# A change to a kernel

A Trainium2 kernel in raw Bass. Each change is traced through the code before it is run; then its result is given, and at the end why.

## The kernel

This version passes the check below.

~~~python
from contextlib import ExitStack
import numpy as np
import concourse.bass as bass
from concourse import mybir
F32 = mybir.dt.float32
F32R = mybir.dt.float32r
ALU = mybir.AluOpType
ACT = mybir.ActivationFunctionType
P = 128
EPS = 1e-5
RATE_EPS = 1e-4
DT_MAX = 10.0
GATE_MIN = 0.25
def before(eng, sem, count):
    if not isinstance(count, int) or count > 0:
        eng.wait_ge(sem, count)
def adaln_block(nc, x_tok_d, x_ch_d, w_d, wmod_d, c_d, cols_d, ident_d, out_d):
    NB, T, C = x_tok_d.shape
    CH = C // P
    TT = T // P
    NS = P
    EXP_MAX = float(np.expm1(DT_MAX))
    with ExitStack() as ctx:
        def sb(name, shape, dt=F32):
            return ctx.enter_context(nc.sbuf_tensor(name, shape, dt))
        def sem(name):
            return ctx.enter_context(nc.semaphore(name))
        w_in = sb("w_in", [P, w_d.shape[1]])
        w_early = w_in[:, 0:CH * 3 * C].rearrange("p (c n) -> p c n", c=CH)
        w_late = w_in[:, CH * 3 * C:CH * 7 * C].rearrange("p (c n) -> p c n", c=CH)
        w_y = w_in[:, CH * 7 * C:]
        IN_U, DT_STATE, GATE = 0, C, C + 2 * NS
        MIX_K, MIX_R, MIX_V, OUT = 0, C, 2 * C, 3 * C
        wmod = sb("wmod", [P, CH, 6 * C])
        w_front = sb("w_front", [P, CH, 2 * NS])
        wf_hi = sb("wf_hi", [P, CH, 2 * NS + C], F32R)
        wf_lo = sb("wf_lo", [P, CH, 2 * NS + C], F32R)
        wl_hi = sb("wl_hi", [P, CH, 3 * C], F32R)
        wl_lo = sb("wl_lo", [P, CH, 3 * C], F32R)
        ident = sb("ident", [P, P])
        cols = sb("cols", [P, 8])
        c_sb = sb("c_sb", [P, CH * NB])
        c_silu = sb("c_silu", [P, CH * NB])
        mod = sb("mod", [P, 12, NB])
        gate_abs = sb("gate_abs", [P, CH, NB])
        gate_sgn = sb("gate_sgn", [P, CH, NB])
        rate = sb("rate", [P, 3])
        half_neg = sb("half_neg", [P, TT])
        eps = sb("eps", [P, TT])
        B_DT, A_LOG, D0, MU_R, MU_K = 0, 1, 2, 4, 6
        x_tok = sb("x_tok", [P, 2, TT, C])
        x_ch = sb("x_ch", [P, 2, CH, T])
        x1 = sb("x1", [P, 2, CH, T])
        stats1 = sb("stats1", [P, TT, 6])
        mv1 = sb("mv1", [P, 5, TT])
        rstd1 = sb("rstd1", [P, TT])
        xn1 = sb("xn1", [P, TT, C])
        stats2 = sb("stats2", [P, TT, 6])
        mv2 = sb("mv2", [P, 5, TT])
        rstd2 = sb("rstd2", [P, TT])
        xn2 = sb("xn2", [P, TT, C])
        h = sb("h", [P, 2, CH, T])
        h_hi = sb("h_hi", [P, CH, T], F32R)
        h_lo = sb("h_lo", [P, CH, T], F32R)
        dt_e = sb("dt_e", [P, T])
        dt_l = sb("dt_l", [P, T])
        decay = sb("decay", [P, T])
        drive = sb("drive", [P, T])
        state = sb("state", [P, T])
        silu = sb("silu", [P, CH, T])
        yg = sb("yg", [P, CH, T])
        z = sb("z", [P, CH, T])
        h2 = sb("h2", [P, CH, T + 1])
        h2_diff = sb("h2_diff", [P, CH, T])
        xr = sb("xr", [P, CH, T])
        xr_hi = sb("xr_hi", [P, CH, T], F32R)
        xr_lo = sb("xr_lo", [P, CH, T], F32R)
        xk = sb("xk", [P, CH, T])
        xk_hi = sb("xk_hi", [P, CH, T], F32R)
        xk_lo = sb("xk_lo", [P, CH, T], F32R)
        k_relu = sb("k_relu", [P, CH, T])
        k_act = sb("k_act", [P, CH, T])
        k_hi = sb("k_hi", [P, CH, T], F32R)
        k_lo = sb("k_lo", [P, CH, T], F32R)
        r_tanh = sb("r_tanh", [P, CH, T])
        r_gate = sb("r_gate", [P, CH, T])
        x2 = sb("x2", [P, CH, T])
        rv = sb("rv", [P, CH, T])
        slot = [ctx.enter_context(nc.psum_tensor(f"slot{i}", [P, CH, T], F32)) for i in range(4)]
        ps_front, ps_y = slot[0], slot[0]
        ps_gate, ps_o = slot[1], slot[1]
        ps_h2, ps_k = slot[2], slot[2]
        ps_x1 = slot[2][:].rearrange("p a b -> p (a b)").rearrange("p (t c) -> p t c", t=TT)
        ps_v, ps_h, ps_r = slot[3], slot[3], slot[3]
        s_wl, s_wy = sem("w_late_in"), sem("w_y_in")
        s_w, s_wmod, s_wmod2, s_cols, s_c, s_id = sem("w_in"), sem("wmod_first_in"), sem("wmod_rest_in"), sem("cols_in"), sem("c_in"), sem("ident_in")
        s_xt = [sem("x_tok_in0"), sem("x_tok_in1")]
        s_xc = [sem("x_ch_in0"), sem("x_ch_in1")]
        s_out = [sem("x2_out0"), sem("x2_out1")]
        mod1_ps, mod1_ok = sem("mod1_ps"), sem("mod1_ok")
        csilu_ok, mod_ps, mod_ok, front_ps, front_ok = sem("csilu_ok"), sem("mod_ps"), sem("mod_ok"), sem("front_ps"), sem("front_ok")
        mod_step, rate_step, rate_exp, rate_ln, rate_ok = sem("mod_step"), sem("rate_step"), sem("rate_exp"), sem("rate_ln"), sem("rate_ok")
        wl_hi_ok, wl_lo_ok = sem("wl_hi_ok"), sem("wl_lo_ok")
        wsplit_hi, wsplit_lo, consts_ok = sem("wsplit_hi"), sem("wsplit_lo"), sem("consts_ok")
        t1_ps, dt_ps, b_ps, g_ps, y_ps, o_ps = sem("t1_ps"), sem("dt_ps"), sem("b_ps"), sem("g_ps"), sem("y_ps"), sem("o_ps")
        t2_ps, t3_ps, k_ps, r_ps, v_ps = sem("t2_ps"), sem("t3_ps"), sem("k_ps"), sem("r_ps"), sem("v_ps")
        h_ok, hhi_ok, e_ok, l_ok, decay_ok, h2_ok = sem("h_ok"), sem("hhi_ok"), sem("e_ok"), sem("l_ok"), sem("decay_ok"), sem("h2_ok")
        silu_ok, relu_ok, tanh_ok, rgate_ok = sem("silu_ok"), sem("relu_ok"), sem("tanh_ok"), sem("rgate_ok")
        st1_ok, mv1_ok, xn1_ok, st2_ok, mv2_ok, xn2_ok = sem("st1_ok"), sem("mv1_ok"), sem("xn1_ok"), sem("st2_ok"), sem("mv2_ok"), sem("xn2_ok")
        halves1_ok, spread1_ok, halves2_ok, spread2_ok = sem("halves1_ok"), sem("spread1_ok"), sem("halves2_ok"), sem("spread2_ok")
        clip_ok, drive_ok, state_ok, yg_ok, z_ok, x1_ok = sem("clip_ok"), sem("drive_ok"), sem("state_ok"), sem("yg_ok"), sem("z_ok"), sem("x1_ok")
        xk_ok, xr_ok, rv_ok = sem("xk_ok"), sem("xr_ok"), sem("rv_ok")
        xkhi_ok, xklo_ok = sem("xkhi_ok"), sem("xklo_ok")
        xrhi_ok, xrlo_ok, khi_ok, klo_ok = sem("xrhi_ok"), sem("xrlo_ok"), sem("khi_ok"), sem("klo_ok")
        hlo_ok, diff_ok, kact_ok, x2_ok = sem("hlo_ok"), sem("diff_ok"), sem("kact_ok"), sem("x2_ok")
        var1_ok, rstd1_ok, var2_ok, rstd2_ok = sem("var1_ok"), sem("rstd1_ok"), sem("var2_ok"), sem("rstd2_ok")
        def col(j):
            return cols[:, j:j + 1]
        def mod_at(j, k):
            return mod[:, j, bass.ds(k, 1)]
        def number(m, r):
            return 2 * m + r
        def turn(m, r):
            return m + r // 2 + 1
        def schedule(eng, iteration):
            for k in range(3):
                iteration(0, k)
            with eng.Fori(1, NB // 2 - 2) as m:
                for r in (1, 2):
                    iteration(m, r)
            for k in range(NB - 3, NB + 2):
                iteration(0, k)
        def only(m, r, k):
            return isinstance(m, int) and 2 * m + r == k
        def runs(m, r, first, last):
            return not isinstance(m, int) or first <= 2 * m + r <= last
        block = ctx.enter_context(nc.Block())
        @block.sync
        def _(sp):
            sp.dma_start(x_tok[:, 0], x_tok_d[0].rearrange("(t p) c -> p t c", p=P)).then_inc(s_xt[0], 16)
            sp.dma_start(w_in[:, 0:CH * 3 * C], w_d[:, 0:CH * 3 * C]).then_inc(s_w, 16)
            wmod_cols = wmod_d.rearrange("(c p) n -> p c n", p=P)
            sp.dma_start(wmod[:, :, 0:2 * C], wmod_cols[:, :, 0:2 * C]).then_inc(s_wmod, 16)
            sp.dma_start(w_y, w_d[:, CH * 7 * C:]).then_inc(s_wy, 16)
            sp.dma_start(wmod[:, :, 2 * C:], wmod_cols[:, :, 2 * C:]).then_inc(s_wmod2, 16)
            sp.dma_start(x_tok[:, 1], x_tok_d[1].rearrange("(t p) c -> p t c", p=P)).then_inc(s_xt[1], 16)
            sp.dma_start(w_in[:, CH * 3 * C:CH * 7 * C], w_d[:, CH * 3 * C:CH * 7 * C]).then_inc(s_wl, 16)
            sp.dma_start(x_ch[:, 0], x_ch_d[0].rearrange("(c p) t -> p c t", p=P)).then_inc(s_xc[0], 16)
            def iteration(m, r):
                k = number(m, r)
                if runs(m, r, 0, NB - 3):
                    before(sp, xn1_ok, k + 1)
                    sp.dma_start(x_tok[:, r % 2], x_tok_d[bass.ds(k + 2, 1)].rearrange("b (t p) c -> p (b t) c", p=P)).then_inc(s_xt[r % 2], 16)
                if runs(m, r, 0, NB - 2):
                    q = (r + 1) % 2
                    before(sp, x1_ok, k)
                    sp.dma_start(x_ch[:, q], x_ch_d[bass.ds(k + 1, 1)].rearrange("b (c p) t -> p (b c) t", p=P)).then_inc(s_xc[q], 16)
                if runs(m, r, 2, NB + 1):
                    before(sp, x2_ok, k - 1)
                    sp.dma_start(out_d[bass.ds(k - 2, 1)].rearrange("b (c p) t -> p (b c) t", p=P), x2[:]).then_inc(s_out[r % 2], 16)
            schedule(sp, iteration)
            for q in range(2):
                sp.wait_ge(s_out[q], 16 * (NB // 2))
        @block.tensor
        def _(pe):
            def product(out, w, at, x):
                for d in range(CH):
                    for c in range(CH):
                        last = nc.tensor.matmul(out[:, d, :], w[:, c, at + d * P:at + (d + 1) * P], x[:, c, :],
                                                start=(c == 0), stop=(c == CH - 1))
                return last
            def split_product(outs, w_hi, w_lo, at, x_hi, x_lo, low_there=None, count=0):
                for w, x, first, final in ((w_hi, x_hi, True, False), (w_lo, x_hi, False, False), (w_hi, x_lo, False, True)):
                    if final and low_there is not None:
                        before(pe, low_there, count)
                    for d, out in enumerate(outs):
                        for c in range(CH):
                            last = nc.tensor.matmul(out, w[:, c, at + d * P:at + (d + 1) * P], x[:, c, :],
                                                    start=(first and c == 0), stop=(final and c == CH - 1))
                return last
            def modulation(first, n, out):
                for j in range(n):
                    for c in range(CH):
                        last = nc.tensor.matmul(out[:, j * NB:(j + 1) * NB], wmod[:, c, (first + j) * P:(first + j + 1) * P],
                                                c_silu[:, c * NB:(c + 1) * NB], start=(c == 0), stop=(c == CH - 1))
                return last
            pe.wait_ge(s_w, 16)
            for a in range(CH):
                for c in range(CH):
                    last = nc.tensor.matmul(slot[1][:, a, 0:2 * NS], w_early[:, c, IN_U + a * P:IN_U + (a + 1) * P], w_early[:, c, DT_STATE:DT_STATE + 2 * NS],
                                            start=(c == 0), stop=(c == CH - 1))
            last.then_inc(front_ps, 1)
            def to_channels(out, x):
                for c in range(CH):
                    for t in range(TT):
                        last = nc.tensor.transpose(out[:, c, t * P:(t + 1) * P], x[:, t, c * P:(c + 1) * P], ident[:])
                return last
            pe.wait_ge(s_id, 16)
            pe.wait_ge(xn1_ok, 1)
            to_channels(ps_h, xn1).then_inc(t1_ps, 1)
            pe.wait_ge(s_wmod, 16)
            pe.wait_ge(csilu_ok, 1)
            modulation(0, 4, slot[2][:, 0, :]).then_inc(mod1_ps, 1)
            def iteration(m, r):
                k = number(m, r)
                if runs(m, r, 0, NB - 1):
                    if only(m, r, 0):
                        pe.wait_ge(wsplit_lo, 2)
                    before(pe, hhi_ok, k + 1)
                    before(pe, yg_ok, k)
                    split_product([ps_front[:, 0, :]], wf_hi, wf_lo, 0, h_hi, h_lo, hlo_ok, k + 1).then_inc(dt_ps, 1)
                    split_product([ps_front[:, 1, :]], wf_hi, wf_lo, NS, h_hi, h_lo).then_inc(b_ps, 1)
                    before(pe, x1_ok, k)
                    split_product([ps_gate[:, d, :] for d in range(CH)], wf_hi, wf_lo, 2 * NS, h_hi, h_lo).then_inc(g_ps, 1)
                    if only(m, r, 0):
                        pe.wait_ge(s_wmod2, 16)
                        modulation(4, 8, slot[2][:, 1, :]).then_inc(mod_ps, 1)
                        pe.wait_ge(xn1_ok, 2)
                        pe.wait_ge(h_ok, 1)
                        to_channels(ps_h, xn1).then_inc(t1_ps, 1)
                        pe.wait_ge(s_wy, 16)
                    before(pe, state_ok, k + 1)
                    for d in range(CH):
                        last = nc.tensor.matmul(ps_y[:, d, :], w_y[:, d * P:(d + 1) * P], state[:], start=True, stop=True)
                    last.then_inc(y_ps, 1)
                if runs(m, r, 1, NB - 1):
                    before(pe, xn2_ok, k)
                    to_channels(ps_h2, xn2).then_inc(t3_ps, 1)
                if runs(m, r, 2, NB + 1):
                    before(pe, khi_ok, k - 1)
                    before(pe, tanh_ok, k - 1)
                    if runs(m, r, 2, NB):
                        split_product([ps_v[:, d, :] for d in range(CH)], wl_hi, wl_lo, MIX_V, k_hi, k_lo, klo_ok, k - 1).then_inc(v_ps, 1)
                    else:
                        product(ps_v, w_late, MIX_V, k_act).then_inc(v_ps, 1)
                if only(m, r, NB):
                    before(pe, xn2_ok, k)
                    to_channels(ps_h2, xn2).then_inc(t3_ps, 1)
                    before(pe, xk_ok, k)
                    product(ps_k, w_late, MIX_K, xk).then_inc(k_ps, 1)
                    before(pe, xr_ok, k)
                    before(pe, rv_ok, k - 1)
                    product(ps_r, w_late, MIX_R, xr).then_inc(r_ps, 1)
                if runs(m, r, 0, NB - 1):
                    if only(m, r, 0):
                        pe.wait_ge(s_wl, 16)
                    before(pe, z_ok, k + 1)
                    before(pe, silu_ok, k + 1)
                    product(ps_o, w_late, OUT, z).then_inc(o_ps, 1)
                if runs(m, r, 1, NB - 2):
                    before(pe, xn1_ok, k + 2)
                    before(pe, h_ok, k + 1)
                    before(pe, rv_ok, k - 1)
                    to_channels(ps_h, xn1).then_inc(t1_ps, 1)
                if runs(m, r, 1, NB - 1):
                    if only(m, r, 1):
                        pe.wait_ge(wl_lo_ok, 1)
                    before(pe, xkhi_ok, k)
                    split_product([ps_k[:, d, :] for d in range(CH)], wl_hi, wl_lo, MIX_K, xk_hi, xk_lo, xklo_ok, k).then_inc(k_ps, 1)
                if runs(m, r, 1, NB - 1):
                    before(pe, xrhi_ok, k)
                    before(pe, rv_ok, k - 1)
                    if runs(m, r, 1, NB - 2):
                        before(pe, h_ok, k + 2)
                    split_product([ps_r[:, d, :] for d in range(CH)], wl_hi, wl_lo, MIX_R, xr_hi, xr_lo, xrlo_ok, k).then_inc(r_ps, 1)
                if runs(m, r, 0, NB - 1):
                    before(pe, x1_ok, k + 1)
                    before(pe, relu_ok, k)
                    if only(m, r, 0):
                        pe.wait_ge(mod_ok, 1)
                    for t in range(TT):
                        for c in range(CH):
                            last = nc.tensor.transpose(ps_x1[:, t, c * P:(c + 1) * P], x1[:, r % 2, c, t * P:(t + 1) * P], ident[:])
                    last.then_inc(t2_ps, 1)
            schedule(pe, iteration)
        @block.scalar
        def _(act):
            act.dma_start(c_sb[:], c_d).then_inc(s_c, 16)
            act.dma_start(cols[:], cols_d).then_inc(s_cols, 16)
            act.dma_start(ident[:], ident_d).then_inc(s_id, 16)
            act.wait_ge(s_c, 16)
            nc.scalar.activation(c_silu[:], c_sb[:], ACT.Silu).then_inc(csilu_ok, 1)
            nc.scalar.preload_act_table_set("natural_log_exp_and_others")
            act.wait_ge(rate_step, 2)
            nc.scalar.activation(rate[:, 1:2], rate[:, 0:1], ACT.Exp, scale=-1.0).then_inc(rate_exp, 1)
            act.wait_ge(rate_exp, 1)
            nc.scalar.activation(rate[:, 2:3], rate[:, 1:2], ACT.Ln, bias=1.0).then_inc(rate_ln, 1)
            def h_evac(k, q):
                before(act, t1_ps, k + 1)
                before(act, z_ok, k - 1)
                for c in range(CH):
                    last = nc.scalar.activation(h[:, q, c, :], ps_h[:, c, :], ACT.Identity, bias=mod_at(c, k), scale=mod_at(2 + c, k))
                last.then_inc(h_ok, 1)
                before(act, h_ok, k + 1)
                before(act, g_ps, k)
                nc.scalar.copy(h_hi[:], h[:, q]).then_inc(hhi_ok, 1)
            act.wait_ge(mod1_ok, 1)
            h_evac(0, 0)
            def high_part(hi, x, there, used, done, k):
                before(act, there, k + 1)
                before(act, used, k)
                nc.scalar.copy(hi[:], x[:]).then_inc(done, 1)
            def iteration(m, r):
                k = number(m, r)
                if runs(m, r, 0, NB - 1):
                    nc.scalar.preload_act_table_set("natural_log_exp_and_others")
                    before(act, dt_ps, k + 1)
                    nc.scalar.activation(dt_e[:], ps_front[:, 0, :], ACT.Exp, bias=col(B_DT)).then_inc(e_ok, 1)
                    before(act, clip_ok, k + 1)
                    nc.scalar.activation(dt_l[:], dt_e[:], ACT.Ln, bias=1.0).then_inc(l_ok, 1)
                    before(act, l_ok, k + 1)
                    before(act, state_ok, k)
                    if only(m, r, 0):
                        act.wait_ge(rate_ok, 1)
                    nc.scalar.activation(decay[:], dt_l[:], ACT.Exp, scale=rate[:, 0:1]).then_inc(decay_ok, 1)
                nc.scalar.preload_act_table_set("silu_and_others")
                if runs(m, r, 0, NB - 1):
                    before(act, g_ps, k + 1)
                    before(act, yg_ok, k)
                    nc.scalar.activation(silu[:], ps_gate[:], ACT.Silu).then_inc(silu_ok, 1)
                if only(m, r, 0):
                    act.wait_ge(s_wl, 16)
                    nc.scalar.copy(wl_hi[:], w_late[:, :, 0:OUT]).then_inc(wl_hi_ok, 1)
                if runs(m, r, 2, NB + 1):
                    before(act, r_ps, k - 1)
                    nc.scalar.activation(r_tanh[:], ps_r[:], ACT.Tanh, scale=0.5).then_inc(tanh_ok, 1)
                    before(act, tanh_ok, k - 1)
                    before(act, rv_ok, k - 2)
                    for c in range(CH):
                        last = nc.scalar.activation(r_gate[:, c, :], r_tanh[:, c, :], ACT.Identity, bias=mod_at(10 + c, k - 2), scale=mod_at(10 + c, k - 2))
                    last.then_inc(rgate_ok, 1)
                if only(m, r, 1):
                    act.wait_ge(mod_ok, 1)
                if runs(m, r, 1, NB):
                    before(act, t3_ps, k)
                    before(act, xr_ok, k - 1)
                    for c in range(CH):
                        last = nc.scalar.activation(h2[:, c, 1:T + 1], ps_h2[:, c, :], ACT.Identity, bias=mod_at(6 + c, k - 1), scale=mod_at(8 + c, k - 1))
                    last.then_inc(h2_ok, 1)
                if runs(m, r, 1, NB - 1):
                    high_part(xk_hi, xk, xk_ok, k_ps, xkhi_ok, k - 1)
                    high_part(xr_hi, xr, xr_ok, r_ps, xrhi_ok, k - 1)
                if runs(m, r, 0, NB - 2):
                    h_evac(k + 1, (r + 1) % 2)
                if runs(m, r, 1, NB):
                    before(act, k_ps, k)
                    nc.scalar.activation(k_relu[:], ps_k[:], ACT.Relu).then_inc(relu_ok, 1)
                    before(act, relu_ok, k)
                    before(act, v_ps, k - 1)
                    before(act, klo_ok, k - 1)
                    if runs(m, r, 1, NB - 1):
                        nc.scalar.activation(k_hi[:], k_relu[:], ACT.Square)
                    nc.scalar.activation(k_act[:], k_relu[:], ACT.Square).then_inc(khi_ok, 1)
            schedule(act, iteration)
        @block.vector
        def _(dve):
            steps = [0]
            def chained(sem_, ins, count=None):
                steps[0] += 1
                ins.then_inc(sem_, 1)
                dve.wait_ge(sem_, steps[0])
            def statistics(x, st, st_ok):
                for t in range(TT):
                    last = nc.vector.bn_stats(st[:, t, :], x[:, t, :])
                last.then_inc(st_ok, 1)
            def mean_variance(st, mv, st_ok, halves_ok, spread_ok, mv_ok, k):
                before(dve, st_ok, k + 1)
                nc.vector.tensor_tensor(mv[:, 2, :], st[:, :, 1], st[:, :, 4], ALU.subtract)
                nc.vector.tensor_tensor(mv[:, 3, :], st[:, :, 2], st[:, :, 5], ALU.add).then_inc(halves_ok, 1)
                before(dve, halves_ok, k + 1)
                nc.vector.scalar_tensor_tensor(mv[:, 0, :], mv[:, 2, :], -0.5, st[:, :, 1], ALU.mult, ALU.add)
                nc.vector.scalar_tensor_tensor(mv[:, 4, :], mv[:, 2, :], 0.25, mv[:, 2, :], ALU.mult, ALU.mult).then_inc(spread_ok, 1)
                before(dve, spread_ok, k + 1)
                nc.vector.scalar_tensor_tensor(mv[:, 1, :], mv[:, 3, :], 1.0 / C, mv[:, 4, :], ALU.mult, ALU.add).then_inc(mv_ok, 1)
            def normalise(xn, x, mv, rstd, done):
                for t in range(TT):
                    last = nc.vector.tensor_scalar(xn[:, t, :], x[:, t, :], mv[:, 0, t:t + 1], rstd[:, t:t + 1], ALU.subtract, ALU.mult)
                last.then_inc(done, 1)
            def ln1_stats(k, q, n):
                before(dve, s_xt[q], 16 * n)
                statistics(x_tok[:, q], stats1, st1_ok)
                mean_variance(stats1, mv1, st1_ok, halves1_ok, spread1_ok, mv1_ok, k)
            def ln1_apply(k, q):
                before(dve, rstd1_ok, k + 1)
                before(dve, t1_ps, k)
                normalise(xn1, x_tok[:, q], mv1, rstd1, xn1_ok)
            nc.vector.memset(half_neg[:], -0.5)
            nc.vector.memset(eps[:], EPS)
            nc.vector.memset(h2[:, :, 0:1], 0.0).then_inc(consts_ok, 1)
            ln1_stats(0, 0, 1)
            dve.wait_ge(s_cols, 16)
            nc.vector.tensor_scalar(rate[:, 1:2], col(A_LOG), -1.0, None, ALU.mult).then_inc(rate_step, 1)
            dve.wait_ge(rate_step, 1)
            nc.vector.tensor_tensor(rate[:, 0:1], rate[:, 1:2], col(A_LOG), ALU.max).then_inc(rate_step, 1)
            ln1_apply(0, 0)
            dve.wait_ge(front_ps, 1)
            nc.vector.tensor_copy(w_front[:], slot[1][:, :, 0:2 * NS]).then_inc(front_ok, 1)
            dve.wait_ge(front_ok, 1)
            nc.vector.tensor_copy(wf_hi[:, :, 0:2 * NS], w_front[:])
            nc.vector.tensor_copy(wf_hi[:, :, 2 * NS:], w_early[:, :, GATE:GATE + C]).then_inc(wsplit_hi, 1)
            dve.wait_ge(wsplit_hi, 1)
            nc.vector.tensor_tensor(wf_lo[:, :, 0:2 * NS], w_front[:], wf_hi[:, :, 0:2 * NS].bitcast(F32), ALU.subtract).then_inc(wsplit_lo, 1)
            nc.vector.tensor_tensor(wf_lo[:, :, 2 * NS:], w_early[:, :, GATE:GATE + C], wf_hi[:, :, 2 * NS:].bitcast(F32), ALU.subtract).then_inc(wsplit_lo, 1)
            dve.wait_ge(mod1_ps, 1)
            chained(mod_step, nc.vector.tensor_copy(mod[:, 0:4, :], slot[2][:, 0, 0:4 * NB].rearrange("p (j b) -> p j b", b=NB)))
            nc.vector.tensor_scalar(mod[:, 2:4, :], mod[:, 2:4, :], 1.0, None, ALU.add).then_inc(mod1_ok, 1)
            dve.wait_ge(rate_ln, 1)
            nc.vector.tensor_scalar(rate[:, 0:1], col(A_LOG), 0.0, RATE_EPS, ALU.max, ALU.add).then_inc(rate_step, 1)
            dve.wait_ge(rate_step, 3)
            nc.vector.tensor_tensor(rate[:, 0:1], rate[:, 0:1], rate[:, 2:3], ALU.add).then_inc(rate_step, 1)
            dve.wait_ge(rate_step, 4)
            nc.vector.tensor_scalar(rate[:, 0:1], rate[:, 0:1], -1.0, None, ALU.mult).then_inc(rate_ok, 1)
            ln1_stats(1, 1, 1)
            def rest_of_modulation():
                dve.wait_ge(mod_ps, 1)
                chained(mod_step, nc.vector.tensor_copy(mod[:, 4:12, :], slot[2][:, 1, 0:8 * NB].rearrange("p (j b) -> p j b", b=NB)))
                chained(mod_step, nc.vector.tensor_scalar(mod[:, 8:10, :], mod[:, 8:10, :], 1.0, None, ALU.add))
                for j, scale in ((4, 1.0), (10, 0.5)):
                    g = mod[:, j:j + CH, :]
                    chained(mod_step, nc.vector.tensor_scalar(gate_abs[:], g, -1.0, None, ALU.mult))
                    chained(mod_step, nc.vector.tensor_tensor(gate_abs[:], gate_abs[:], g, ALU.max))
                    chained(mod_step, nc.vector.tensor_scalar(gate_abs[:], gate_abs[:], GATE_MIN, scale, ALU.max, ALU.mult))
                    chained(mod_step, nc.vector.tensor_scalar(gate_sgn[:], g, 0.0, 2.0, ALU.is_ge, ALU.mult))
                    chained(mod_step, nc.vector.tensor_scalar(gate_sgn[:], gate_sgn[:], -1.0, None, ALU.add))
                    chained(mod_step, nc.vector.tensor_tensor(g, gate_sgn[:], gate_abs[:], ALU.mult))
                nc.vector.sem_inc(mod_ok, 1)
            def low_part(lo, x, hi, there, used, done, k):
                before(dve, there, k + 1)
                before(dve, used, k)
                nc.vector.tensor_tensor(lo[:], x[:], hi[:].bitcast(F32), ALU.subtract).then_inc(done, 1)
            def mix(out, mu, done):
                for c in range(CH):
                    last = nc.vector.scalar_tensor_tensor(out[:, c, :], h2_diff[:, c, :], col(mu + c), h2[:, c, 0:T], ALU.mult, ALU.add)
                last.then_inc(done, 1)
            def iteration(m, r):
                k = number(m, r)
                p = r % 2
                front, middle, tail = runs(m, r, 0, NB - 1), runs(m, r, 1, NB), runs(m, r, 2, NB + 1)
                if middle:
                    before(dve, t2_ps, k)
                    statistics(ps_x1, stats2, st2_ok)
                if front:
                    before(dve, e_ok, k + 1)
                    nc.vector.tensor_scalar(dt_e[:], dt_e[:], EXP_MAX, None, ALU.min).then_inc(clip_ok, 1)
                if middle:
                    mean_variance(stats2, mv2, st2_ok, halves2_ok, spread2_ok, mv2_ok, k - 1)
                if front:
                    before(dve, decay_ok, k + 1)
                    before(dve, b_ps, k + 1)
                    nc.vector.scalar_tensor_tensor(drive[:], decay[:], 1.0, ps_front[:, 1, :], ALU.subtract, ALU.mult).then_inc(drive_ok, 1)
                    before(dve, drive_ok, k + 1)
                    before(dve, y_ps, k)
                    nc.vector.tensor_tensor_scan(state[:], decay[:], drive[:], 0.0, ALU.mult, ALU.subtract).then_inc(state_ok, 1)
                if only(m, r, 0):
                    ln1_apply(1, 1)
                if middle:
                    before(dve, rstd2_ok, k)
                    before(dve, t3_ps, k - 1)
                    normalise(xn2, ps_x1, mv2, rstd2, xn2_ok)
                if front:
                    before(dve, y_ps, k + 1)
                    before(dve, silu_ok, k + 1)
                    nc.vector.tensor_tensor(yg[:], silu[:], ps_y[:], ALU.mult).then_inc(yg_ok, 1)
                    before(dve, yg_ok, k + 1)
                    before(dve, o_ps, k)
                    before(dve, h_ok, k + 1)
                    for c in range(CH):
                        last = nc.vector.scalar_tensor_tensor(z[:, c, :], h[:, p, c, :], col(D0 + c), yg[:, c, :], ALU.mult, ALU.add)
                    last.then_inc(z_ok, 1)
                if only(m, r, 0):
                    rest_of_modulation()
                if runs(m, r, 1, NB - 2):
                    ln1_apply(k + 1, (r + 1) % 2)
                if tail:
                    before(dve, v_ps, k - 1)
                    before(dve, rgate_ok, k - 1)
                    before(dve, x2_ok, k - 2)
                    nc.vector.tensor_tensor(rv[:], r_gate[:], ps_v[:], ALU.mult).then_inc(rv_ok, 1)
                    if only(m, r, NB + 1):
                        before(dve, rv_ok, k - 1)
                        before(dve, s_out[(r + 1) % 2], 16 * turn(m, r - 3))
                        nc.vector.tensor_tensor(x2[:], x1[:, p], rv[:], ALU.add).then_inc(x2_ok, 1)
                if middle:
                    if only(m, r, NB):
                        before(dve, h2_ok, k)
                        nc.vector.tensor_tensor(h2_diff[:], h2[:, :, 1:T + 1], h2[:, :, 0:T], ALU.subtract).then_inc(diff_ok, 1)
                    before(dve, diff_ok, k)
                    before(dve, xkhi_ok, k - 1)
                    mix(xk, MU_K, xk_ok)
                if middle:
                    before(dve, xrlo_ok, k - 1)
                    mix(xr, MU_R, xr_ok)
                    if runs(m, r, 1, NB - 1):
                        low_part(xk_lo, xk, xk_hi, xkhi_ok, k_ps, xklo_ok, k - 1)
                if front:
                    before(dve, o_ps, k + 1)
                    before(dve, s_xc[p], 16 * turn(m, r))
                    before(dve, x2_ok, k - 1)
                    for c in range(CH):
                        last = nc.vector.scalar_tensor_tensor(x1[:, p, c, :], ps_o[:, c, :], mod_at(4 + c, k), x_ch[:, p, c, :], ALU.mult, ALU.add)
                    last.then_inc(x1_ok, 1)
                if runs(m, r, 0, NB - 3):
                    ln1_stats(k + 2, p, turn(m, r + 2))
            schedule(dve, iteration)
        @block.gpsimd
        def _(pool):
            def inv_std(mv, rstd, mv_ok, var_ok, rstd_ok, k):
                before(pool, mv_ok, k + 1)
                nc.gpsimd.tensor_tensor(rstd[:], mv[:, 1, :], eps[:], ALU.add).then_inc(var_ok, 1)
                before(pool, var_ok, k + 1)
                nc.gpsimd.tensor_tensor(rstd[:], rstd[:], half_neg[:], ALU.pow).then_inc(rstd_ok, 1)
            def low_part(lo, x, hi, there, used, done, k):
                before(pool, there, k + 1)
                before(pool, used, k)
                nc.gpsimd.tensor_tensor(lo[:], x, hi[:].bitcast(F32), ALU.subtract).then_inc(done, 1)
            pool.wait_ge(consts_ok, 1)
            inv_std(mv1, rstd1, mv1_ok, var1_ok, rstd1_ok, 0)
            low_part(h_lo, h[:, 0], h_hi, hhi_ok, g_ps, hlo_ok, 0)
            def iteration(m, r):
                k = number(m, r)
                p = r % 2
                if runs(m, r, 0, NB - 2):
                    inv_std(mv1, rstd1, mv1_ok, var1_ok, rstd1_ok, k + 1)
                if runs(m, r, 1, NB):
                    inv_std(mv2, rstd2, mv2_ok, var2_ok, rstd2_ok, k - 1)
                if runs(m, r, 1, NB - 1):
                    before(pool, h2_ok, k)
                    before(pool, xr_ok, k - 1)
                    nc.gpsimd.tensor_tensor(h2_diff[:], h2[:, :, 1:T + 1], h2[:, :, 0:T], ALU.subtract).then_inc(diff_ok, 1)
                if runs(m, r, 2, NB):
                    before(pool, rv_ok, k - 1)
                    before(pool, s_out[(r + 1) % 2], 16 * turn(m, r - 3))
                    nc.gpsimd.tensor_tensor(x2[:], x1[:, p], rv[:], ALU.add).then_inc(x2_ok, 1)
                if runs(m, r, 1, NB - 1):
                    low_part(xr_lo, xr[:], xr_hi, xrhi_ok, r_ps, xrlo_ok, k - 1)
                if runs(m, r, 0, NB - 2):
                    low_part(h_lo, h[:, (r + 1) % 2], h_hi, hhi_ok, g_ps, hlo_ok, k + 1)
                if only(m, r, 0):
                    pool.wait_ge(wl_hi_ok, 1)
                    nc.gpsimd.tensor_tensor(wl_lo[:], w_late[:, :, 0:OUT], wl_hi[:].bitcast(F32), ALU.subtract).then_inc(wl_lo_ok, 1)
                if runs(m, r, 1, NB - 1):
                    low_part(k_lo, k_act[:], k_hi, khi_ok, v_ps, klo_ok, k - 1)
            schedule(pool, iteration)
def kernel(**inputs):
    import concourse.bacc as bacc
    from concourse.bass_utils import run_bass_kernel_spmd
    a = {name.replace("L0_", "").replace("attn_", "").replace("ffn_", ""): np.asarray(v) for name, v in inputs.items()}
    C = a["x"].shape[2]
    def halves(w):
        return w.reshape(-1, P, w.shape[1]).transpose(1, 0, 2).reshape(P, -1)
    x = np.ascontiguousarray(a["x"])
    arrays = {
        "x_tok": x,
        "x_ch": np.ascontiguousarray(x.transpose(0, 2, 1)),
        "weights": np.ascontiguousarray(np.concatenate([
            halves(np.concatenate([a["W_in"][:C], a["W_dt"].T, a["W_state"].T, a["W_in"][C:].T], axis=1)),
            halves(np.concatenate([a["W_k"].T, a["W_r"].T, a["W_v"].T, a["W_out"].T], axis=1)),
            halves(a["W_C"].T),
        ], axis=1)),
        "wmod": np.ascontiguousarray(a["wmod"]),
        "c": np.ascontiguousarray(halves(a["c"].T)),
        "cols": np.ascontiguousarray(np.stack([a["b_dt"], a["A_log"], *(v.reshape(-1, P)[i] for v in (a["D"], a["mu_r"], a["mu_k"])
                                                                        for i in range(2))], axis=1)),
        "ident": np.eye(P, dtype=np.float32),
    }
    arrays = {f"{name}_in": v for name, v in arrays.items()}
    nc = bacc.Bacc("TRN2", target_bir_lowering=False, num_devices=1)
    aps = [nc.dram_tensor(name, v.shape, F32, kind="ExternalInput").ap() for name, v in arrays.items()]
    out = nc.dram_tensor("x2_out", arrays["x_ch_in"].shape, F32, kind="ExternalOutput").ap()
    adaln_block(nc, *aps, out)
    got = run_bass_kernel_spmd(nc, [arrays], core_ids=[0]).results[0]["x2_out"]
    return np.ascontiguousarray(got.transpose(0, 2, 1))
~~~

## The check

Each version is built for the chip and then run in the instruction-level simulator with its race detector on. The run must end, and the outputs must be finite and agree with the reference within bounds. A version can fail by a data race, a semaphore race, a deadlock, NaN or inf, wrong values, a read of memory that it has not written, or a refusal by the build. The simulator fills memory that was never written with NaN and refuses most reads of bytes that still belong to an earlier tile.

## Change 1, to the kernel above

~~~diff
--- before.py
+++ after.py
@@ -4,6 +4,7 @@
 from concourse import mybir
 F32 = mybir.dt.float32
 F32R = mybir.dt.float32r
+BF16 = mybir.dt.bfloat16
 ALU = mybir.AluOpType
 ACT = mybir.ActivationFunctionType
 P = 128
@@ -46,6 +47,7 @@
         gate_sgn = sb("gate_sgn", [P, CH, NB])
         rate = sb("rate", [P, 3])
         half_neg = sb("half_neg", [P, TT])
+        zeros = sb("zeros", [P, T], BF16)
         eps = sb("eps", [P, TT])
         B_DT, A_LOG, D0, MU_R, MU_K = 0, 1, 2, 4, 6
         x_tok = sb("x_tok", [P, 2, TT, C])
@@ -112,6 +114,8 @@
         xk_ok, xr_ok, rv_ok = sem("xk_ok"), sem("xr_ok"), sem("rv_ok")
         xkhi_ok, xklo_ok = sem("xkhi_ok"), sem("xklo_ok")
         xrhi_ok, xrlo_ok, khi_ok, klo_ok = sem("xrhi_ok"), sem("xrlo_ok"), sem("khi_ok"), sem("klo_ok")
+        h2_half_ok, xk_half_ok, v_half_ps, rv_half_ok, x2_half_ok = sem("h2_half_ok"), sem("xk_half_ok"), sem("v_half_ps"), sem("rv_half_ok"), sem("x2_half_ok")
+        zeros_ok = sem("zeros_ok")
         hlo_ok, diff_ok, kact_ok, x2_ok = sem("hlo_ok"), sem("diff_ok"), sem("kact_ok"), sem("x2_ok")
         var1_ok, rstd1_ok, var2_ok, rstd2_ok = sem("var1_ok"), sem("rstd1_ok"), sem("var2_ok"), sem("rstd2_ok")
         def col(j):
@@ -155,12 +159,16 @@
                     q = (r + 1) % 2
                     before(sp, x1_ok, k)
                     sp.dma_start(x_ch[:, q], x_ch_d[bass.ds(k + 1, 1)].rearrange("b (c p) t -> p (b c) t", p=P)).then_inc(s_xc[q], 16)
-                if runs(m, r, 2, NB + 1):
+                if only(m, r, NB + 1):
+                    for c in range(CH):
+                        sp.wait_ge(x2_half_ok, c + 1)
+                        sp.dma_start(out_d[k - 2, c * P:(c + 1) * P], x2[:, c]).then_inc(s_out[r % 2], 16)
+                elif runs(m, r, 2, NB + 1):
                     before(sp, x2_ok, k - 1)
                     sp.dma_start(out_d[bass.ds(k - 2, 1)].rearrange("b (c p) t -> p (b c) t", p=P), x2[:]).then_inc(s_out[r % 2], 16)
             schedule(sp, iteration)
-            for q in range(2):
-                sp.wait_ge(s_out[q], 16 * (NB // 2))
+            sp.wait_ge(s_out[0], 16 * (NB // 2))
+            sp.wait_ge(s_out[1], 16 * (NB // 2 + 1))
         @block.tensor
         def _(pe):
             def product(out, w, at, x):
@@ -184,6 +192,11 @@
                         last = nc.tensor.matmul(out[:, j * NB:(j + 1) * NB], wmod[:, c, (first + j) * P:(first + j + 1) * P],
                                                 c_silu[:, c * NB:(c + 1) * NB], start=(c == 0), stop=(c == CH - 1))
                 return last
+            def keep_warm(out, n):
+                for _ in range(n):
+                    nc.tensor.matmul(out, zeros[:, 0:P], zeros[:], start=True, stop=True)
+            pe.wait_ge(zeros_ok, 1)
+            keep_warm(slot[0][:, 0, :], 16)
             pe.wait_ge(s_w, 16)
             for a in range(CH):
                 for c in range(CH):
@@ -195,52 +208,77 @@
                     for t in range(TT):
                         last = nc.tensor.transpose(out[:, c, t * P:(t + 1) * P], x[:, t, c * P:(c + 1) * P], ident[:])
                 return last
+            def x1_to_tokens(k, p):
+                before(pe, x1_ok, k + 1)
+                before(pe, relu_ok, k)
+                if isinstance(k, int) and k == 0:
+                    pe.wait_ge(mod_ok, 1)
+                for t in range(TT):
+                    for c in range(CH):
+                        last = nc.tensor.transpose(ps_x1[:, t, c * P:(c + 1) * P], x1[:, p, c, t * P:(t + 1) * P], ident[:])
+                last.then_inc(t2_ps, 1)
+            pe.wait_ge(s_wmod, 16)
+            pe.wait_ge(csilu_ok, 1)
+            modulation(0, 4, slot[2][:, 0, :]).then_inc(mod1_ps, 1)
             pe.wait_ge(s_id, 16)
             pe.wait_ge(xn1_ok, 1)
             to_channels(ps_h, xn1).then_inc(t1_ps, 1)
-            pe.wait_ge(s_wmod, 16)
-            pe.wait_ge(csilu_ok, 1)
-            modulation(0, 4, slot[2][:, 0, :]).then_inc(mod1_ps, 1)
+            keep_warm(slot[0][:, 0, :], 6)
             def iteration(m, r):
                 k = number(m, r)
                 if runs(m, r, 0, NB - 1):
                     if only(m, r, 0):
-                        pe.wait_ge(wsplit_lo, 2)
+                        pe.wait_ge(wsplit_lo, 1)
                     before(pe, hhi_ok, k + 1)
                     before(pe, yg_ok, k)
                     split_product([ps_front[:, 0, :]], wf_hi, wf_lo, 0, h_hi, h_lo, hlo_ok, k + 1).then_inc(dt_ps, 1)
                     split_product([ps_front[:, 1, :]], wf_hi, wf_lo, NS, h_hi, h_lo).then_inc(b_ps, 1)
+                    if only(m, r, 0):
+                        pe.wait_ge(wsplit_lo, 2)
+                    if only(m, r, 1):
+                        x1_to_tokens(0, 0)
                     before(pe, x1_ok, k)
                     split_product([ps_gate[:, d, :] for d in range(CH)], wf_hi, wf_lo, 2 * NS, h_hi, h_lo).then_inc(g_ps, 1)
                     if only(m, r, 0):
-                        pe.wait_ge(s_wmod2, 16)
-                        modulation(4, 8, slot[2][:, 1, :]).then_inc(mod_ps, 1)
-                        pe.wait_ge(xn1_ok, 2)
-                        pe.wait_ge(h_ok, 1)
-                        to_channels(ps_h, xn1).then_inc(t1_ps, 1)
                         pe.wait_ge(s_wy, 16)
                     before(pe, state_ok, k + 1)
                     for d in range(CH):
                         last = nc.tensor.matmul(ps_y[:, d, :], w_y[:, d * P:(d + 1) * P], state[:], start=True, stop=True)
                     last.then_inc(y_ps, 1)
+                    if only(m, r, 0):
+                        pe.wait_ge(xn1_ok, 2)
+                        pe.wait_ge(h_ok, 1)
+                        to_channels(ps_h, xn1).then_inc(t1_ps, 1)
+                        pe.wait_ge(s_wmod2, 16)
+                        modulation(4, 8, slot[2][:, 1, :]).then_inc(mod_ps, 1)
                 if runs(m, r, 1, NB - 1):
                     before(pe, xn2_ok, k)
                     to_channels(ps_h2, xn2).then_inc(t3_ps, 1)
                 if runs(m, r, 2, NB + 1):
                     before(pe, khi_ok, k - 1)
                     before(pe, tanh_ok, k - 1)
-                    if runs(m, r, 2, NB):
+                    if only(m, r, NB + 1):
+                        for d in range(CH):
+                            for c in range(CH):
+                                last = nc.tensor.matmul(ps_v[:, d, :], w_late[:, c, MIX_V + d * P:MIX_V + (d + 1) * P], k_act[:, c, :],
+                                                        start=(c == 0), stop=(c == CH - 1))
+                            last.then_inc(v_half_ps, 1)
+                    else:
                         split_product([ps_v[:, d, :] for d in range(CH)], wl_hi, wl_lo, MIX_V, k_hi, k_lo, klo_ok, k - 1).then_inc(v_ps, 1)
-                    else:
-                        product(ps_v, w_late, MIX_V, k_act).then_inc(v_ps, 1)
                 if only(m, r, NB):
                     before(pe, xn2_ok, k)
                     to_channels(ps_h2, xn2).then_inc(t3_ps, 1)
-                    before(pe, xk_ok, k)
-                    product(ps_k, w_late, MIX_K, xk).then_inc(k_ps, 1)
-                    before(pe, xr_ok, k)
+                    keep_warm(slot[0][:, 0, :], 12)
+                    pe.wait_ge(h2_half_ok, 2)
+                    for c in range(CH):
+                        pe.wait_ge(xk_half_ok, c + 1)
+                        for d in range(CH):
+                            last = nc.tensor.matmul(ps_k[:, d, :], w_late[:, c, MIX_K + d * P:MIX_K + (d + 1) * P], xk[:, c, :],
+                                                    start=(c == 0), stop=(c == CH - 1))
+                    last.then_inc(k_ps, 1)
+                    before(pe, xrhi_ok, k)
                     before(pe, rv_ok, k - 1)
-                    product(ps_r, w_late, MIX_R, xr).then_inc(r_ps, 1)
+                    split_product([ps_r[:, d, :] for d in range(CH)], wl_hi, wl_lo, MIX_R, xr_hi, xr_lo, xrlo_ok, k).then_inc(r_ps, 1)
                 if runs(m, r, 0, NB - 1):
                     if only(m, r, 0):
                         pe.wait_ge(s_wl, 16)
@@ -263,15 +301,8 @@
                     if runs(m, r, 1, NB - 2):
                         before(pe, h_ok, k + 2)
                     split_product([ps_r[:, d, :] for d in range(CH)], wl_hi, wl_lo, MIX_R, xr_hi, xr_lo, xrlo_ok, k).then_inc(r_ps, 1)
-                if runs(m, r, 0, NB - 1):
-                    before(pe, x1_ok, k + 1)
-                    before(pe, relu_ok, k)
-                    if only(m, r, 0):
-                        pe.wait_ge(mod_ok, 1)
-                    for t in range(TT):
-                        for c in range(CH):
-                            last = nc.tensor.transpose(ps_x1[:, t, c * P:(c + 1) * P], x1[:, r % 2, c, t * P:(t + 1) * P], ident[:])
-                    last.then_inc(t2_ps, 1)
+                if runs(m, r, 1, NB - 1):
+                    x1_to_tokens(k, r % 2)
             schedule(pe, iteration)
         @block.scalar
         def _(act):
@@ -313,8 +344,8 @@
                     if only(m, r, 0):
                         act.wait_ge(rate_ok, 1)
                     nc.scalar.activation(decay[:], dt_l[:], ACT.Exp, scale=rate[:, 0:1]).then_inc(decay_ok, 1)
-                nc.scalar.preload_act_table_set("silu_and_others")
                 if runs(m, r, 0, NB - 1):
+                    nc.scalar.preload_act_table_set("silu_and_others")
                     before(act, g_ps, k + 1)
                     before(act, yg_ok, k)
                     nc.scalar.activation(silu[:], ps_gate[:], ACT.Silu).then_inc(silu_ok, 1)
@@ -336,9 +367,13 @@
                     before(act, xr_ok, k - 1)
                     for c in range(CH):
                         last = nc.scalar.activation(h2[:, c, 1:T + 1], ps_h2[:, c, :], ACT.Identity, bias=mod_at(6 + c, k - 1), scale=mod_at(8 + c, k - 1))
-                    last.then_inc(h2_ok, 1)
+                        if only(m, r, NB):
+                            last.then_inc(h2_half_ok, 1)
+                    if not only(m, r, NB):
+                        last.then_inc(h2_ok, 1)
                 if runs(m, r, 1, NB - 1):
                     high_part(xk_hi, xk, xk_ok, k_ps, xkhi_ok, k - 1)
+                if runs(m, r, 1, NB):
                     high_part(xr_hi, xr, xr_ok, r_ps, xrhi_ok, k - 1)
                 if runs(m, r, 0, NB - 2):
                     h_evac(k + 1, (r + 1) % 2)
@@ -395,21 +430,23 @@
             ln1_apply(0, 0)
             dve.wait_ge(front_ps, 1)
             nc.vector.tensor_copy(w_front[:], slot[1][:, :, 0:2 * NS]).then_inc(front_ok, 1)
+            dve.wait_ge(mod1_ps, 1)
+            chained(mod_step, nc.vector.tensor_copy(mod[:, 0:4, :], slot[2][:, 0, 0:4 * NB].rearrange("p (j b) -> p j b", b=NB)))
+            nc.vector.tensor_scalar(mod[:, 2:4, :], mod[:, 2:4, :], 1.0, None, ALU.add).then_inc(mod1_ok, 1)
             dve.wait_ge(front_ok, 1)
             nc.vector.tensor_copy(wf_hi[:, :, 0:2 * NS], w_front[:])
             nc.vector.tensor_copy(wf_hi[:, :, 2 * NS:], w_early[:, :, GATE:GATE + C]).then_inc(wsplit_hi, 1)
             dve.wait_ge(wsplit_hi, 1)
             nc.vector.tensor_tensor(wf_lo[:, :, 0:2 * NS], w_front[:], wf_hi[:, :, 0:2 * NS].bitcast(F32), ALU.subtract).then_inc(wsplit_lo, 1)
             nc.vector.tensor_tensor(wf_lo[:, :, 2 * NS:], w_early[:, :, GATE:GATE + C], wf_hi[:, :, 2 * NS:].bitcast(F32), ALU.subtract).then_inc(wsplit_lo, 1)
-            dve.wait_ge(mod1_ps, 1)
-            chained(mod_step, nc.vector.tensor_copy(mod[:, 0:4, :], slot[2][:, 0, 0:4 * NB].rearrange("p (j b) -> p j b", b=NB)))
-            nc.vector.tensor_scalar(mod[:, 2:4, :], mod[:, 2:4, :], 1.0, None, ALU.add).then_inc(mod1_ok, 1)
             dve.wait_ge(rate_ln, 1)
             nc.vector.tensor_scalar(rate[:, 0:1], col(A_LOG), 0.0, RATE_EPS, ALU.max, ALU.add).then_inc(rate_step, 1)
             dve.wait_ge(rate_step, 3)
             nc.vector.tensor_tensor(rate[:, 0:1], rate[:, 0:1], rate[:, 2:3], ALU.add).then_inc(rate_step, 1)
             dve.wait_ge(rate_step, 4)
             nc.vector.tensor_scalar(rate[:, 0:1], rate[:, 0:1], -1.0, None, ALU.mult).then_inc(rate_ok, 1)
+            dve.wait_ge(hhi_ok, 1)
+            nc.vector.tensor_tensor(h_lo[:], h[:, 0], h_hi[:].bitcast(F32), ALU.subtract).then_inc(hlo_ok, 1)
             ln1_stats(1, 1, 1)
             def rest_of_modulation():
                 dve.wait_ge(mod_ps, 1)
@@ -471,26 +508,35 @@
                     rest_of_modulation()
                 if runs(m, r, 1, NB - 2):
                     ln1_apply(k + 1, (r + 1) % 2)
-                if tail:
+                if only(m, r, NB + 1):
+                    before(dve, rgate_ok, k - 1)
+                    before(dve, s_out[(r + 1) % 2], 16 * turn(m, r - 3))
+                    for c in range(CH):
+                        dve.wait_ge(v_half_ps, c + 1)
+                        nc.vector.tensor_tensor(rv[:, c], r_gate[:, c], ps_v[:, c], ALU.mult).then_inc(rv_half_ok, 1)
+                        dve.wait_ge(rv_half_ok, c + 1)
+                        nc.vector.tensor_tensor(x2[:, c], x1[:, p, c], rv[:, c], ALU.add).then_inc(x2_half_ok, 1)
+                elif tail:
                     before(dve, v_ps, k - 1)
                     before(dve, rgate_ok, k - 1)
                     before(dve, x2_ok, k - 2)
                     nc.vector.tensor_tensor(rv[:], r_gate[:], ps_v[:], ALU.mult).then_inc(rv_ok, 1)
-                    if only(m, r, NB + 1):
-                        before(dve, rv_ok, k - 1)
-                        before(dve, s_out[(r + 1) % 2], 16 * turn(m, r - 3))
-                        nc.vector.tensor_tensor(x2[:], x1[:, p], rv[:], ALU.add).then_inc(x2_ok, 1)
-                if middle:
-                    if only(m, r, NB):
-                        before(dve, h2_ok, k)
-                        nc.vector.tensor_tensor(h2_diff[:], h2[:, :, 1:T + 1], h2[:, :, 0:T], ALU.subtract).then_inc(diff_ok, 1)
+                if only(m, r, NB):
+                    for c in range(CH):
+                        dve.wait_ge(h2_half_ok, c + 1)
+                        nc.vector.tensor_tensor(h2_diff[:, c], h2[:, c, 1:T + 1], h2[:, c, 0:T], ALU.subtract).then_inc(diff_ok, 1)
+                        before(dve, diff_ok, k + c)
+                        nc.vector.scalar_tensor_tensor(xk[:, c, :], h2_diff[:, c, :], col(MU_K + c), h2[:, c, 0:T], ALU.mult, ALU.add).then_inc(xk_half_ok, 1)
+                elif middle:
                     before(dve, diff_ok, k)
                     before(dve, xkhi_ok, k - 1)
                     mix(xk, MU_K, xk_ok)
                 if middle:
                     before(dve, xrlo_ok, k - 1)
                     mix(xr, MU_R, xr_ok)
-                    if runs(m, r, 1, NB - 1):
+                    if only(m, r, NB):
+                        low_part(xr_lo, xr, xr_hi, xrhi_ok, r_ps, xrlo_ok, k - 1)
+                    else:
                         low_part(xk_lo, xk, xk_hi, xkhi_ok, k_ps, xklo_ok, k - 1)
                 if front:
                     before(dve, o_ps, k + 1)
@@ -513,9 +559,9 @@
                 before(pool, there, k + 1)
                 before(pool, used, k)
                 nc.gpsimd.tensor_tensor(lo[:], x, hi[:].bitcast(F32), ALU.subtract).then_inc(done, 1)
+            nc.gpsimd.memset(zeros[:], 0.0).then_inc(zeros_ok, 1)
             pool.wait_ge(consts_ok, 1)
             inv_std(mv1, rstd1, mv1_ok, var1_ok, rstd1_ok, 0)
-            low_part(h_lo, h[:, 0], h_hi, hhi_ok, g_ps, hlo_ok, 0)
             def iteration(m, r):
                 k = number(m, r)
                 p = r % 2
~~~

### Trace

Step 1. The diff in order.
- New `BF16`, new SBUF tile `zeros` [P, T], six new semaphores.
- SP: iteration NB+1 stores two halves of `x2` on `s_out[1]`; the final waits change.
- PE prologue: `keep_warm` into `slot[0][:, 0, :]`; the first modulation moves ahead of the first `to_channels`; `x1_to_tokens` is factored out.
- PE iteration 0: `wsplit_lo` is awaited in two stages; the second transpose and the modulation rest move after y; the k = 0 x1 transposes move into iteration 1.
- PE tail: v in halves (`v_half_ps`), K product with c outermost, R as a split product.
- ACT: silu preload only for front iterations; `h2_half_ok` at NB; `xr_hi` also at NB.
- DVE: mod1 earlier, first `h_lo` taken from Pool, tail in halves, `xr_lo` at NB.
- Pool: `zeros` memset; first `h_lo` dropped.

Step 2. What is T? `split_product` issues d=0 with start, then d=1 with start, then accumulates onto d=0 again. By the Trainium skill's PSUM page, a second `first_mm` in one bank would clear the first group's bits, so the passing version needs each half in its own bank. With four slots in 16 KiB, T = 512: each half is exactly one 2 KiB bank. C = 256 from `range(2)` in the column packing. `zeros` adds 1 KiB; the large tiles sum to about 184 KiB of roughly 208. Space is sufficient, and about 91 semaphores are declared.

Step 3. `keep_warm`. Both operands are bf16, K = 128, M = 128, N = 512: legal. Pool's `memset(zeros[:], 0.0).then_inc(zeros_ok, 1)` precedes every read, through `pe.wait_ge(zeros_ok, 1)`; Pool issues it before any wait. The 16 and 6 matmuls land in slot 0 before anyone reads it; PE's dt product with start overwrites. At NB the 12 matmuls write slot 0 bank 0. Is `ps_y` of NB-1 still being read? PE awaited `z_ok` NB in iteration NB-1, and z follows `before(dve, yg_ok, k + 1)`, so that read has completed. ACT's Exp precedes state, hence y. No front remains at NB.

Step 4. Prologue order. PE now waits for `csilu_ok` and `s_wmod` before `xn1_ok`. ACT does csilu first, with no dependency on PE. DVE does `ln1_apply(0,0)` (Pool rstd), `front_ps`, `mod1_ps`: PE supplies them in that order. ACT's rate steps need `rate_step` 2, issued on DVE before `ln1_apply`. Then `mod1_ok` and `t1_ps` 1 release `h_evac(0,0)`. DVE's new `dve.wait_ge(hhi_ok, 1)` comes after `mod1_ok` and `rate_ok`, so no cycle closes.

Step 5. `hlo_ok` now has two incrementers. DVE gives 1. Pool's next, k+1 = 1, waits `hhi_ok` 2 and `g_ps` 1; `g_ps` 1 follows PE's wait `hlo_ok` 1. So the second increment and the overwrite of `h_lo` are both ordered. ACT's overwrite of `h_hi` also waits for `g_ps` 1.

Step 6. `wsplit_lo` 1. dt and B read columns 0:2*NS of `wf_lo`, written by the first subtract, which increments to 1; `wf_hi` was awaited by DVE through `wsplit_hi`. The gate product reads the rest after `wsplit_lo` 2. Slot 1, holding the front product, was read under `front_ok`, before those subtracts.

Step 7. Iteration 0 on PE: dt, b, g, y (`state_ok` 1), then `xn1_ok` 2, `h_ok` 1, transposes (`t1_ps` 2), modulation into slot 2 bank 1, `mod_ps`. DVE: scan, `ln1_apply(1,1)`, yg, z, then `rest_of_modulation` waits `mod_ps`. PE reaches it without z; z is needed only for the later o product. ACT's silu, wl_hi, then `h_evac(1)` with `t1_ps` 2: supplied. `ln1_apply(2)` still waits `t1_ps` 2.

Step 8. Moved x1 transposes. At k = 1 PE waits `hhi_ok` 2, `yg_ok` 1, `hlo_ok` 2, does dt and b, then `x1_to_tokens(0, 0)`: `x1_ok` 1, `mod_ok` 1. DVE's iteration 1 starts with `t2_ps` 1. Can DVE be required earlier? `hlo_ok` 2 comes from Pool after ACT; `x1_ok` 1 is in DVE's iteration 0. No. `mod_ok` follows the chained copies out of slot 2. At the end of k = 1, `x1_to_tokens(1, 1)` makes `t2_ps` 2; a middle k gives k+1; k = NB-1 gives NB, as iteration NB wants. `only(m, r, 1)` cannot match inside the loop, where m is no int.

Step 9. ACT tables. At NB and NB+1 no front runs, so `silu_and_others` of NB-1 stays loaded. Both versions use Tanh, Identity, Relu, Square under that set.

Step 10. Iteration NB. ACT writes h2[:, 0], then h2[:, 1], incrementing `h2_half_ok` each time. DVE per c: h2_diff, `diff_ok` (NB-1 before, so NB+c: matches `k + c`), xk. Was dropping `xkhi_ok` NB-1 safe for xk? DVE's own `low_part(xk_lo...)` in iteration NB-1 waited for it. PE waits `h2_half_ok` 2 before overwriting slot 2, since `ps_h2` shares it. The c-outer K groups sit in two banks (step 2), so neither start clears the other.

Then `xr_ok` NB, ACT `xr_hi` (`r_ps` NB-1), `xrhi_ok` NB, DVE `xr_lo`, `xrlo_ok` NB, PE R. DVE awaited `xrlo_ok` NB-1 first, so Pool's increments precede. ACT does xr_hi before waiting `k_ps`, and PE needs only xk for `k_ps`: no cycle. `rv_ok` NB-1 is issued on DVE before the xk work.

Step 11. Iteration NB+1. PE waits `khi_ok` NB and `tanh_ok` NB, so `ps_r` has been read. v half 0 is bank 0; DVE reads it while PE writes bank 1: no collision. Does rv overwrite Pool's read of it? DVE waits `s_out[0]` at 16·NB/2, the store of k = NB, which followed `x2_ok` NB-1, hence Pool's add. That also frees x2. Each `rv_half_ok` wait precedes its x2 add; x1 parity is 1, block NB-1. No remaining waiter needs the missing last `rv_ok`, `x2_ok`, `v_ps`, `xk_ok` or `h2_ok`.

Step 12. Output semaphores. Even k = 2..NB gives NB/2 stores; odd k = 3..NB-1 gives NB/2-1, plus two halves: NB/2+1. The DMA page warns about two DMAs in flight on one semaphore, but the only wait after them is the full total, which needs every increment. Shapes are [P, T] on both sides.

Step 13. Weighing. No step left a fault. The riskiest new access is DVE's write of `rv[:, c]` and `x2[:, c]` without `x2_ok`; `before(dve, s_out[(r + 1) % 2], 16 * turn(m, r - 3))` closes it. The forecast is that the version passes.

Verdict before the run: it passes the check (chance of passing: 88 in 100).

### Result

The version passed the check.

## Why change 1 passed

A near version failed with a data race:

~~~text
PsumBankConflict: PSUM bank conflict (core 0): PE WRITE(slot2) and the earlier Activation READ(slot2) both use PSUM bank 5, partitions 0-31, and nothing orders them: the earlier instruction is Activation instruction #271 and engine PE is only synchronized with Activation instructions through #270.
Prior Instruction I-1563 : ACT Activation out=[dt.float32@h2_set+514:[[1026, 128], [1, 512]]] in=[dt.float32@slot2_set+512:[[1024, 128], [1, 512]], dt.float32@mod_set+127:[[192, 128], [1, 1]], dt.float32@mod_set+159:[[192, 128], [1, 1]], 0] func=ActivationFunctionType.Identity  update:S[h2_half_ok]++1
[cut]
~~~

From that version to this one:

~~~diff
--- before.py
+++ after.py
@@ -270,4 +270,5 @@
                     to_channels(ps_h2, xn2).then_inc(t3_ps, 1)
                     keep_warm(slot[0][:, 0, :], 12)
+                    pe.wait_ge(h2_half_ok, 2)
                     for c in range(CH):
                         pe.wait_ge(xk_half_ok, c + 1)
~~~

A place easily broken is iteration NB, where K now starts on half of `xk`. `ps_h2, ps_k = slot[2], slot[2]` share two banks. The K loop is c-outermost, so after `pe.wait_ge(xk_half_ok, c + 1)` with c = 0 it writes `ps_k[:, d, :]` for both d = 0 and d = 1. `xk_half_ok` 1 follows only `h2_half_ok` 1, so it shows ACT finished with half 0 and says nothing of half 1. `pe.wait_ge(h2_half_ok, 2)` covers ACT's second read.

The near version lacks only that line. Its message names the ACT read at `slot2_set+512`, the instruction that updates `h2_half_ok`, against a PE write in bank 5. PE was synchronized only through ACT #270, and the unordered read is #271. The message as printed, which is cut, gives no PE instruction; the c = 0, d = 1 matmul is likely, since the c = 1 matmuls wait for `xk_half_ok` 2, which follows `h2_half_ok` 2.

In the kernel before the change, `before(pe, xk_ok, k)` did the work: `mix(xk, MU_K, xk_ok)` came after the whole-tile `h2_diff` and `before(dve, h2_ok, k)`, hence after both ACT reads.

The deciding rule is the Trainium skill's PSUM rule: two engines on one bank and quadrant must be ordered by a semaphore. The message applies the same rule. The chip was not run.

The trace in hindsight. The forecast was right. Step 10 decided it: "PE waits `h2_half_ok` 2 before overwriting slot 2, since `ps_h2` shares it". It did not spell out that c = 0 already writes the d = 1 bank, which is why `xk_half_ok` 1 is too weak. Step 13 ranked the tail writes of `rv` and `x2` as riskiest; the near run shows a failure at the K product instead.

Step 2 inferred T = 512 from the need for separate banks, since the shapes are not printed. The message's strides, 1024 for slot 2 and 1026 for `h2`, agree with it. The pass settles in the simulator the semaphore totals of steps 5, 8, 10 and 12.

To carry over. When a whole-tile wait is split into halves and the consumer's loop is turned contraction-outermost, check that its first half's wait also covers the earlier readers of every output bank it writes, not just its input.
